# A change to a kernel

A Trainium2 kernel in raw Bass. Each change is traced through the code before it is run; then its result is given, and at the end why.

## The inputs

From the reference program:

~~~python
kernel_name = 'mk_flamingo_gated_d1_seqx_r4_7a1491'
~~~

The reference program's inputs, by name, type and shape:

~~~text
x: float32 [16, 112, 256]
ctx_1024: float32 [16, 375, 256]
mask_Bx1xSxS2_if1: int32 [16, 1, 112, 375]
g_xattn: float32 [1]
g_ffn: float32 [1]
L0_xattn_Wq: float32 [256, 256]
L0_xattn_bq: float32 [256]
L0_xattn_Wo: float32 [256, 256]
L0_xattn_bo: float32 [256]
L0_ffn_rhs: float32 [256, 256]
~~~

## The kernel

This version passes the check below. Parts that the changes do not touch are left out, as marked.

~~~python
from contextlib import ExitStack
from concourse import mybir
F32 = mybir.dt.float32
BF16 = mybir.dt.bfloat16
I32 = mybir.dt.int32
ALU = mybir.AluOpType
ACT = mybir.ActivationFunctionType
AX_X = mybir.AxisListType.X
MASKED = -(2.0 ** 100)
ROUND = 1.5 * 2.0 ** 23
INT8_MAX = 127.0
LN_EPS = 1e-5
# ... lines 13 to 15 left out
HI, MID, LO = 0, 1, 2
Q_PARTS = (HI, HI, HI, MID, MID, LO)
K_PARTS = (HI, MID, LO, HI, MID, HI)
def flamingo_gated_block(nc, x, ctx_t, mask, g_xattn, g_ffn, wq_t, bq, wo_t, bo, rhs_t, out):
    NB, S, D = x.shape
    KEYS = mask.shape[2]
    P = 128
    DC = D // P
    H = 16
    DK = D // H
    HH = H // 2
    KPAD = 384
    KC = KPAD // P
    CHUNK = [min(P, KEYS - c * P) for c in range(KC)]
    G = 4
    NG = H // G
    UNITS = NG * KC
# ... lines 33 to 38 stand in the diff
    GROUPS = ((0, 1), (1, MB)) + tuple((b, b + MB) for b in range(MB, NB, MB))
    with ExitStack() as stack_:
        def sb(name, shape, dt=F32):
# ... lines 42 to 44 left out
        def sem(name):
            return stack_.enter_context(nc.semaphore(name))
        ident = sb("ident", [P, P])
        ident_bf = sb("ident_bf", [P, P], BF16)
        ones = sb("ones", [P, P])
        one_pairs = sb("one_pairs", [P, P])
        ones_bf = sb("ones_bf", [P, 1], BF16)
        wq_sb = sb("wq_sb", [P, DC, D])
# ... lines 53 to 57 left out
        tanh_g = sb("tanh_g", [S, 2])
# ... lines 59 to 66 left out
        scale_row = sb("scale_row", [S, D])
# ... lines 68 to 77 left out
        stats1 = sb("stats1", [S, 6])
# ... lines 79 to 99 left out
        o_t = sb("o_t", [P, NG * S])
        inv_sum = sb("inv_sum", [S, H])
        attn = sb("attn", [S, D])
# ... lines 103 to 108 left out
        centred = sb("centred", [S, D])
# ... lines 110 to 114 left out
        q_low = sb("q_low", [S, D])
        q_round = sb("q_round", [S, D])
        q_int_t = sb("q_int_t", [P, DC, S], BF16)
        ffn = sb("ffn", [S, D])
        final = sb("final", [S, 2, 2, D])
        rows_ps = [bank(f"rows_ps{i}") for i in range(NR)]
# ... lines 121 to 126 stand in the diff
        s_warm = sem("ones_matrix_ready")
        s_gates = sem("gates_loaded")
        s_ident = sem("ident_ready")
        s_const = sem("constants_ready")
        s_ones = [sem(f"ones_rows{i}_written") for i in range(NB4)]
# ... lines 132 to 134 left out
        s_tanh = sem("tanh_ready")
# ... lines 136 to 147 left out
        s_stats1 = sem("stats1_ready")
# ... lines 149 to 155 left out
        s_max = sem("row_max_ready")
# ... lines 157 to 159 left out
        s_pv = sem("pv_done")
        s_o = sem("o_t_copied")
        s_stats2 = sem("stats2_ready")
        s_rstd2 = sem("rstd2_ready")
        s_amax = sem("amax_ready")
# ... lines 165 to 170 stand in the diff
        JOBS = {
            1: [("v0", 2)], 2: [("m1", 0), ("v1", 2)], 3: [("ot", -1)], 4: [("k0", 3)], 5: [("q8", -2)],
# ... lines 173 to 185 stand in the diff
        def jobs_at(t, u):
# ... lines 187 to 197 stand in the diff
        KINDS = sorted({k for k, _ in order})
        s_job = {k: sem(f"job_{k}_ready") for k in KINDS}
        s_read = {k: sem(f"job_{k}_read") for k in KINDS}
        job_at = {job: i for i, job in enumerate(order)}
        def job_bank(kind, b):
            return job_ps[job_at[(kind, b)] % NJ]
        def has(b):
            return 0 <= b < NB
# ... lines 206 to 214 left out
        def _(sp):
            def load_x(j):
                if j >= 2:
                    sp.wait_ge(s_y, 2 * (j - 1))
                    sp.wait_ge(s_xbo, 2 * (j - 1))
                sp.dma_start(x_sb[:, j % 2, :, :], x[2 * j:2 * j + 2].rearrange("b s d -> s b d")
                             ).then_inc(s_x[j % 2], 16)
            def load_ctx(b):
                if b >= NC:
                    sp.wait_ge(s_job["k1"], b - NC + 1)
                sp.dma_start(ctx_sb[:, b % NC, :, :], ctx_t[b]).then_inc(s_ctx[b % NC], 16)
            def load_masks(i):
                bs = slice(*GROUPS[i])
                sp.dma_start(mask_sb[:, bs, :], mask[bs].rearrange("b s k -> s b k")).then_inc(s_mask[i], 16)
            def fill_stack(b, parts, src, dst, landed, part):
                if b >= NB4:
                    sp.wait_ge(s_st, UNITS * (b - NB4 + 1))
# ... lines 232 to 236 left out
            def fill_k(b, part):
                sp.wait_ge((s_khi, s_kmid, s_klo)[part], DC * (b + 1))
                fill_stack(b, K_PARTS, k_part, k_stack, s_kst, part)
            def fill_q(b, part):
                sp.wait_ge((s_qhi, s_qmid, s_qlo)[part], b + 1)
                fill_stack(b, Q_PARTS, q_part, q_stack, s_qst, part)
            def max_rows(b, a):
                sp.wait_ge(s_read[f"m{a}"], b + 1)
                if b >= NB4:
                    sp.wait_ge(s_st, UNITS * (b - NB4 + 1))
                sp.dma_start(q_stack[TERMS:STACK, b % NB4, :, a, :], m_t[:, a, :]).then_inc(s_mrow[a][b % 2], 16)
            load_x(0)
            sp.dma_start(wq_sb[:], wq_t).then_inc(s_wq, 16)
            load_ctx(0)
            sp.dma_start(bq_sb[:], bq).then_inc(s_bq, 16)
            load_ctx(1)
# ... lines 253 to 255 left out
            load_masks(0)
            sp.dma_start(rhs_sb[:], rhs_t).then_inc(s_rhs_w, 16)
            load_masks(1)
# ... lines 259 to 285 stand in the diff
                b = t - 2
                if NB - 2 <= b < NB:
                    sp.wait_ge(s_final, b + 1)
                    sp.dma_start(out[b], final[:, b // 2 % 2, b % 2, :]).then_inc(s_out[b // 2 % 2], 16)
                elif has(b) and b % 2 == 1:
# ... lines 291 to 293 left out
            stores = [16 * len(range(i, NB // 2, 2)) for i in range(2)]
            stores[(NB // 2 - 1) % 2] += 16
# ... lines 296 to 298 left out
        def _(pe):
            def bank_free(kind, b):
                i = job_at[(kind, b)]
                if i >= NJ:
                    k, bb = order[i - NJ]
                    pe.wait_ge(s_read[k], bb + 1)
            def mm(out_, lhs_t, rhs, start=True, stop=True):
                return nc.tensor.matmul(out_, lhs_t, rhs, start=start, stop=stop, skip_group_check=True)
# ... lines 307 to 312 left out
            def v_transpose(b, c):
                pe.wait_ge(s_read["k1"], b + 1)
# ... lines 315 to 318 left out
            def y_transpose(b):
                pe.wait_ge(s_y, b + 1)
                for c in range(DC):
                    ins = nc.tensor.transpose(job_bank("xt", b)[:, c * S:(c + 1) * S],
                                              y_sb[:, c * P:(c + 1) * P], ident[0:S, 0:S])
                return ins
            def q_projection(b):
                pe.wait_ge(s_read["xt"], b + 1)
                for a in range(DC):
                    for c in range(DC):
                        ins = mm(job_bank("qp", b)[:, a * S:(a + 1) * S], wq_sb[:, c, a * P:(a + 1) * P],
                                 y_t[:, c, :], c == 0, c == DC - 1)
                return ins
            def max_transpose(b, a):
                pe.wait_ge(s_mpart, 2 * b + a + 1)
                return nc.tensor.transpose(job_bank(f"m{a}", b)[0:3 * HH, 0:S // 2].bitcast(BF16),
                                           m_part[:, a, :, :].rearrange("q n h -> q (n h)"),
# ... lines 336 to 345 stand in the diff
                    ins = nc.tensor.transpose(job_bank("nt", b)[:, c * S:(c + 1) * S],
                                              attn[:, c * P:(c + 1) * P], ident[0:S, 0:S])
                return ins
            def out_projection(b):
                pe.wait_ge(s_wo, 16)
                pe.wait_ge(s_read["nt"], b + 1)
                for c in range(DC):
                    ins = mm(job_bank("wo", b)[0:S, 0:D], attn_t[:, c, :], wo_sb[:, c, :], c == 0, c == DC - 1)
                return ins
            def q_int_transpose(b):
                pe.wait_ge(s_qround, b + 1)
                for c in range(DC):
                    ins = nc.tensor.transpose(
                        job_bank("q8", b)[:, c * S:(c + 1) * S],
# ... lines 360 to 365 stand in the diff
                return ins
            run = {
                "k0": lambda b: k_projection(b, 0), "k1": lambda b: k_projection(b, 1),
                "v0": lambda b: v_transpose(b, 0), "v1": lambda b: v_transpose(b, 1),
                "v2": lambda b: v_transpose(b, 2), "xt": y_transpose, "qp": q_projection,
                "m0": lambda b: max_transpose(b, 0), "m1": lambda b: max_transpose(b, 1),
                "ot": o_transpose, "nt": attn_transpose, "wo": out_projection,
                "q8": q_int_transpose, "ff": ffn_product,
            }
            def row_scores(b, h):
# ... lines 376 to 378 left out
                r = H * b + h
                if r >= NR:
                    pe.wait_ge(s_max, r - NR + 1)
                mm(rows_ps[r % NR][0:S, 0:KEYS], q_stack[0:TERMS, b % NB4, h % HH, h // HH, :],
                   k_stack[0:TERMS, b % NB4, h % HH, h // HH, 0:KEYS]).then_inc(s_rows, 1)
            def scores_t(n, masked):
# ... lines 385 to 394 left out
                if masked:
                    mm(tile[:, 0:G * S].rearrange("k (j q) -> k j q", j=G), penalty[:, b, c * P:(c + 1) * P],
                       ident_bf[0:S, 0:S].unsqueeze(1).to_broadcast([S, G, S]), True, False)
                for j in range(G):
                    h = G * g + j
                    ins = mm(tile[:, j * S:(j + 1) * S],
                             k_stack[0:STACK, b % NB4, h % HH, h // HH, c * P:(c + 1) * P],
                             q_stack[0:STACK, b % NB4, h % HH, h // HH, :], not masked, not masked or j == G - 1)
                ins.then_inc(s_st, 1)
            def pv(n):
                b, g, c = n // UNITS, n % UNITS // KC, n % KC
                if n % UNITS == 0:
                    pe.wait_ge(s_read["v2"], b + 1)
# ... lines 408 to 415 stand in the diff
            def rhs_transpose(_):
                pe.wait_ge(s_rhs, 1)
                for c in range(DC):
                    for a in range(DC):
                        ins = nc.tensor.transpose(
                            job_bank("rt", 0)[:, (c * D + a * P) // 2:(c * D + (a + 1) * P) // 2].bitcast(BF16),
                            rhs_qt[:, a, c * P:(c + 1) * P], ident_bf[:, :])
                return ins
            def scale_broadcast(_):
                pe.wait_ge(s_diag, 1)
                for a in range(DC):
                    ins = mm(job_bank("sc", 0)[0:S, a * P:(a + 1) * P], ones[:, 0:S], scale_diag[:, a, :])
                return ins
            def sum_penalties(i):
                pe.wait_ge(s_pen, penalties_for(MB * i + 1))
                for b in range(MB * i, MB * (i + 1)):
                    ins = mm(job_bank(f"f{i}", 0)[0:1, 0:KEYS], ones_bf[0:S, 0:1], penalty[:, b, 0:KEYS],
                             b == MB * i, b == MB * (i + 1) - 1)
                return ins
# ... lines 435 to 440 stand in the diff
                    if has(t + 1):
                        for h in heads_in(t, u):
                            row_scores(t + 1, h)
                    if 0 <= n + 1 < UNITS * NB:
                        scores_t(n + 1, masked)
# ... lines 446 to 452 stand in the diff
            for _ in range(WARM_UP):
                mm(st_ps[0][:, 0:P], ones[:, :], ones[:, :])
# ... lines 455 to 457 left out
            for t in PERIODS:
# ... lines 459 to 462 left out
            with pe.If(unmasked):
                for t in PERIODS:
# ... lines 465 to 471 left out
        def _(act):
            step = [0]
            def settle(ins):
                step[0] += 1
                ins.then_inc(s_act, 1)
                act.wait_ge(s_act, step[0])
            def exp(n):
                b, c = n // UNITS, n % KC
                act.wait_ge(s_st, n + 1)
                if n >= NP_:
                    act.wait_ge(s_pv, n - NP_ + 1)
                nc.scalar.activation(p_t[0:CHUNK[c], n % NP_, :], st_ps[n % NT][0:CHUNK[c], 0:G * S],
                                     ACT.Exp).then_inc(s_p, 1)
            def k_copy(b, a):
                act.wait_ge(s_job[f"k{a}"], b + 1)
                if a == 0 and b >= 2:
                    act.wait_ge(s_job["v2"], b - 1)
                    act.wait_ge(s_krest, DC * (b - 1))
                nc.scalar.activation(k32[:, b % 2, a, :], job_bank(f"k{a}", b)[:, 0:KEYS], ACT.Identity,
                                     bias=bq_sb[:, a:a + 1]).then_inc(s_read[f"k{a}"], 1)
            def k_high(b, a):
                if a == 0 and b >= 2:
                    stacked(act, s_kst, b - 2, len(K_PARTS))
                act.wait_ge(s_read[f"k{a}"], b + 1)
                nc.scalar.copy(k_part[:, b % 2, HI, a, 0:KEYS], k32[:, b % 2, a, :]).then_inc(s_khi, 1)
            def v_copy(b, c):
                act.wait_ge(s_job[f"v{c}"], b + 1)
                if b == 0 and c == 0:
                    act.wait_ge(s_const, 3)
                if c == 0 and b >= 4:
                    act.wait_ge(s_pv, UNITS * (b - 3))
                n = CHUNK[c]
                nc.scalar.copy(
                    v_ones[0:n, b % 4, c, :, 0:DK].rearrange("k (a h) d -> k a h d", a=DC),
                    job_bank(f"v{c}", b)[0:n, 0:D].rearrange("k (a d h) -> k a h d", a=DC, d=DK),
                ).then_inc(s_read[f"v{c}"], 1)
            def y_copy(b):
                act.wait_ge(s_job["xt"], b + 1)
                if b >= 1:
                    act.wait_ge(s_job["qp"], b)
                nc.scalar.copy(y_t[:, :, :].rearrange("p c q -> p (c q)"),
                               job_bank("xt", b)[:, 0:DC * S]).then_inc(s_read["xt"], 1)
            def q_copy(b):
                act.wait_ge(s_job["qp"], b + 1)
                if b >= 1:
                    act.wait_ge(s_qrest, b)
                for a in range(DC):
                    ins = nc.scalar.activation(q32[:, a, :], job_bank("qp", b)[:, a * S:(a + 1) * S],
                                               ACT.Identity, bias=bq_scaled[:, a:a + 1], scale=DK ** -0.5)
                ins.then_inc(s_read["qp"], 1)
                act.wait_ge(s_read["qp"], b + 1)
                if b >= 2:
                    stacked(act, s_qst, b - 2, len(Q_PARTS))
                nc.scalar.copy(q_part[:, b % 2, HI, :, :], q32[:, :, :]).then_inc(s_qhi, 1)
            def max_copy(b, a):
                act.wait_ge(s_job[f"m{a}"], b + 1)
                if b >= 1:
                    act.wait_ge(s_mrow[a][(b - 1) % 2], 16 * ((b - 1) // 2 + 1))
# ... lines 530 to 539 stand in the diff
                    act.wait_ge(s_job["wo"], b)
                nc.scalar.copy(attn_t[:, :, :].rearrange("p c q -> p (c q)"),
                               job_bank("nt", b)[:, 0:DC * S]).then_inc(s_read["nt"], 1)
            def q_int_copy(b):
                act.wait_ge(s_job["q8"], b + 1)
                if b >= 1:
                    act.wait_ge(s_job["ff"], b)
                nc.scalar.activation(q_int_t[:, :, :].rearrange("p c q -> p (c q)"), job_bank("q8", b)[:, 0:DC * S],
                                     ACT.Copy, bias=-ROUND).then_inc(s_read["q8"], 1)
            def ones_rows(j, half):
                n = HH // 2
                rows = k_stack[TERMS:STACK, j, n * half:n * (half + 1), :, :].rearrange("p h a n -> p (h a n)")
                pairs = rows.bitcast(F32).rearrange("p (r n) -> p r n", n=P)
                nc.scalar.copy(pairs, one_pairs[TERMS:STACK, :].unsqueeze(1).to_broadcast([3, n * DC * KPAD // 2 // P, P])
                               ).then_inc(s_ones[j], 1)
            act.wait_ge(s_pairs, 1)
            for half in range(2):
                ones_rows(1, half)
            act.wait_ge(s_bq, 16)
            nc.scalar.mul(bq_scaled[:, :], bq_sb[:, :], DK ** -0.5).then_inc(s_bias, 1)
            act.wait_ge(s_bias, 1)
            def gate():
                act.wait_ge(s_gates, 16 * 3)
                nc.scalar.activation(tanh_g[:, :], gates[:, :], ACT.Tanh).then_inc(s_tanh, 1)
                act.wait_ge(s_tanh, 1)
                nc.scalar.activation(bo_row[:, :], bo_row[:, :], ACT.Copy, scale=tanh_g[:, 0:1]).then_inc(s_bo, 1)
            def fill_first_q(part):
                act.wait_ge((s_qhi, s_qmid, s_qlo)[part], 1)
                for i in [i for i, p in enumerate(Q_PARTS) if p == part]:
                    act.dma_start(
# ... lines 570 to 613 stand in the diff
                        max_copy(t, 1)
                    if u == 3 and has(t + 2):
                        v_copy(t + 2, 1)
                    if u == 5 and has(t + 3):
                        k_copy(t + 3, 0)
                    if t == NB and u == 4:
                        attn_copy(t - 1)
                    if u == 6 and has(t - 2):
# ... lines 622 to 631 stand in the diff
                        y_copy(t + 3)
                    if u == 11 and has(t + 3):
                        k_copy(t + 3, 1)
                        k_high(t + 3, 1)
        @block.vector
        def _(dve):
            step = [0]
            def settle(ins):
                step[0] += 1
                ins.then_inc(s_dve, 1)
                dve.wait_ge(s_dve, step[0])
            def max_of_row(b, h):
                r = H * b + h
# ... lines 645 to 649 left out
                nc.vector.tensor_tensor_reduce(
                    out=masked_scores[:, r % NR, :], in0=rows_ps[r % NR][0:S, 0:KEYS],
                    in1=penalty[:, b, 0:KEYS], scale=1.0, scalar=LOWEST, op0=ALU.add, op1=ALU.max,
                    accum_out=row_max[:, b % 2, h:h + 1]).then_inc(s_max, 1)
            def k_mid(b, a):
                dve.wait_ge(s_krest, DC * b + a + 1)
                if a == 0 and b >= 2:
                    stacked(dve, s_kst, b - 2, len(K_PARTS))
                nc.vector.tensor_copy(k_part[:, b % 2, MID, a, 0:KEYS], k_rest[:, a, :]).then_inc(s_kmid, 1)
            def q_mid(b):
                dve.wait_ge(s_qrest, b + 1)
                if b >= 2:
                    stacked(dve, s_qst, b - 2, len(Q_PARTS))
                nc.vector.tensor_copy(q_part[:, b % 2, MID, :, :], q_rest[:, :, :]).then_inc(s_qmid, 1)
            def x_statistics(b):
                dve.wait_ge(s_x[b // 2 % 2], 16 * (b // 4 + 1))
                settle(nc.vector.bn_stats(stats1[:, :], x_sb[:, b // 2 % 2, b % 2, :]))
                if b >= 1:
                    dve.wait_ge(s_rstd1, b)
                    dve.wait_ge(s_y, b)
                nc.vector.bn_aggr(mv1[:, :], stats1[:, :]).then_inc(s_stats1, 1)
            def normalise(b):
                dve.wait_ge(s_stats1, b + 1)
                dve.wait_ge(s_rstd1, b + 1)
                if b >= 1:
                    dve.wait_ge(s_job["xt"], b)
                nc.vector.tensor_scalar(y_sb[:, :], x_sb[:, b // 2 % 2, b % 2, :], mv1[:, 0:1], rstd1[:, 0:1],
                                        ALU.subtract, ALU.mult).then_inc(s_y, 1)
            def make_penalties(i):
                bs = slice(*GROUPS[i])
                dve.wait_ge(s_mask[i], 16)
                nc.vector.tensor_scalar(penalty[:, bs, 0:KEYS], mask_sb[:, bs, :], 0.0, MASKED,
                                        ALU.is_equal, ALU.mult).then_inc(s_pen, 1)
            def lowest_penalty(i):
                dve.wait_ge(s_job[f"f{i}"], 1)
                nc.vector.tensor_reduce(masked_min[:, i:i + 1], job_bank(f"f{i}", 0)[0:1, 0:KEYS], AX_X, ALU.min
                                        ).then_inc(s_read[f"f{i}"], 1)
            def mask_flag():
                for i in range(NB // MB):
                    dve.wait_ge(s_read[f"f{i}"], 1)
                nc.vector.tensor_reduce(lowest_min[:, :], masked_min[:, :], AX_X, ALU.min).then_inc(s_lowest, 1)
                dve.wait_ge(s_lowest, 1)
# ... lines 692 to 704 stand in the diff
                dve.wait_ge(s_job["wo"], b + 1)
                dve.wait_ge(s_xbo, b + 1)
                if b >= 2:
                    dve.wait_ge(s_final, b - 1)
                nc.vector.scalar_tensor_tensor(out=x1[:, b % 2, :], in0=job_bank("wo", b)[0:S, 0:D],
                                               scalar=tanh_g[:, 0:1], in1=x_bo[:, b % 6, :],
                                               op0=ALU.mult, op1=ALU.add).then_inc(s_read["wo"], 1)
                dve.wait_ge(s_read["wo"], b + 1)
                settle(nc.vector.bn_stats(stats2[:, :], x1[:, b % 2, :]))
# ... lines 714 to 717 left out
            def quant_scale_last():
# ... lines 719 to 724 left out
                dve.wait_ge(s_read["ff"], b - 1)
                nc.vector.tensor_scalar(row_scale[:, b % 2:b % 2 + 1], amax_n[:, :], 1.0 / INT8_MAX, None, ALU.mult)
                settle(nc.vector.reciprocal(inv_scale[:, :], amax_n[:, :]))
                nc.vector.tensor_scalar(to_int[:, :], inv_scale[:, :], rstd2[:, 0:1], INT8_MAX,
                                        ALU.mult, ALU.mult).then_inc(s_toint, 1)
            def centre(b):
# ... lines 731 to 733 left out
                settle(nc.vector.tensor_scalar(centred[:, :], x1[:, b % 2, :], mv2[:, 0:1], None, ALU.subtract))
                nc.vector.tensor_reduce(amax[:, :], centred[:, :], AX_X, ALU.max,
                                        apply_absolute_value=True).then_inc(s_amax, 1)
            def round_rows(b):
                dve.wait_ge(s_toint, b + 1)
                settle(nc.vector.tensor_scalar(q_low[:, :], centred[:, :], to_int[:, 0:1], INT8_MAX,
                                               ALU.mult, ALU.min))
                if b >= 1:
                    dve.wait_ge(s_job["q8"], b)
                nc.vector.tensor_scalar(q_round[:, :], q_low[:, :], -INT8_MAX, ROUND,
                                        ALU.max, ALU.add).then_inc(s_qround, 1)
# ... lines 745 to 750 stand in the diff
                                               scalar=row_scale[:, b % 2:b % 2 + 1], in1=scale_row[:, :],
                                               op0=ALU.mult, op1=ALU.mult).then_inc(s_read["ff"], 1)
            def add_up_last():
                b = NB - 1
                dve.wait_ge(s_read["ff"], b + 1)
# ... lines 756 to 760 left out
            def ffn_weight_scale():
                dve.wait_ge(s_rhs_w, 16)
                settle(nc.vector.tensor_reduce(rhs_amax[:, :], rhs_sb[:, :, :], AX_X, ALU.max,
                                               apply_absolute_value=True))
                settle(nc.vector.tensor_scalar(rhs_scale[:, :], rhs_amax[:, :], AMAX_FLOOR, 1.0 / INT8_MAX,
                                               ALU.max, ALU.mult))
                settle(nc.vector.reciprocal(rhs_inv[:, :], rhs_scale[:, :]))
            def ffn_weight_round():
                for a in range(DC):
                    ins = nc.vector.tensor_scalar(rhs_round[:, a, :], rhs_sb[:, a, :], rhs_inv[:, a:a + 1],
                                                  INT8_MAX, ALU.mult, ALU.min)
                settle(ins)
                settle(nc.vector.tensor_scalar(rhs_sb[:, :, :], rhs_round[:, :, :], -INT8_MAX, ROUND,
                                               ALU.max, ALU.add))
            def ffn_weight_int():
                nc.vector.tensor_scalar(rhs_qt[:, :, :], rhs_sb[:, :, :], -ROUND, None, ALU.add).then_inc(s_rhs, 1)
                dve.wait_ge(s_ident, 2)
                for a in range(DC):
# ... lines 779 to 811 stand in the diff
                    if u == 4 and has(t - 1) and t < NB:
                        divide_by_sum(t - 1)
                    if u == 10 and has(t - 1) and t < NB:
                        gated_residual(t - 1)
                    for h in heads:
                        max_of_row(t + 1, h)
# ... lines 818 to 824 stand in the diff
                        divide_by_sum(t - 1)
                    if u == 2 and has(t - 2):
                        round_rows(t - 2)
                    if u == 3 and has(t + 2) and t + 2 >= 2:
                        k_mid(t + 2, 1)
                    if u == 4 and has(t + 2) and t + 2 >= 2:
                        q_mid(t + 2)
                    if u == 4 and t == NB:
# ... lines 833 to 836 left out
                    if u == (6 if t >= 0 else 8) and has(t + 3):
                        normalise(t + 3)
                    if u == 7 and has(t - 2):
                        ffn_scale(t - 2)
                        if t - 2 == NB - 1:
                            add_up_last()
                    if u == 10 and has(t + 3) and t >= 0:
                        k_mid(t + 3, 0)
                    if u == 10 and has(t - 1) and t < NB:
                        spread_of_x1(t - 1)
                    if u == 11 and has(t - 1) and t < NB:
                        centre(t - 1)
                    if (t, u) in PENALTY_UNITS:
                        make_penalties(PENALTY_UNITS[(t, u)])
                    if (t, u) in MIN_UNITS:
# ... lines 852 to 861 stand in the diff
            def settle(ins):
                step[0] += 1
                ins.then_inc(s_pool, 1)
                pool.wait_ge(s_pool, step[0])
            def k_rest_of(b, a):
# ... lines 867 to 870 left out
                nc.gpsimd.tensor_tensor(k_rest[:, a, :], k32[:, b % 2, a, :], k_part[:, b % 2, HI, a, 0:KEYS],
                                        ALU.subtract).then_inc(s_krest, 1)
            def k_low(b, a):
# ... lines 874 to 877 left out
                nc.gpsimd.tensor_tensor(k_part[:, b % 2, LO, a, 0:KEYS], k_rest[:, a, :],
                                        k_part[:, b % 2, MID, a, 0:KEYS], ALU.subtract).then_inc(s_klo, 1)
            def q_rest_of(b):
                pool.wait_ge(s_qhi, b + 1)
                if b >= 1:
                    pool.wait_ge(s_qmid, b)
                    pool.wait_ge(s_qlo, b)
                nc.gpsimd.tensor_tensor(q_rest[:, :, :], q32[:, :, :], q_part[:, b % 2, HI, :, :],
                                        ALU.subtract).then_inc(s_qrest, 1)
            def q_low_of(b):
                pool.wait_ge(s_qrest, b + 1)
                pool.wait_ge(s_qmid, b + 1)
                nc.gpsimd.tensor_tensor(q_part[:, b % 2, LO, :, :], q_rest[:, :, :],
                                        q_part[:, b % 2, MID, :, :], ALU.subtract).then_inc(s_qlo, 1)
            def split_max(b, a):
                pool.wait_ge(s_max, H * b + HH * (a + 1))
                if b >= 1:
                    pool.wait_ge(s_job[f"m{a}"], b)
# ... lines 896 to 904 left out
            def add_bo(b):
                pool.wait_ge(s_bo, 1)
                pool.wait_ge(s_x[b // 2 % 2], 16 * (b // 4 + 1))
                if b >= 6:
                    pool.wait_ge(s_read["wo"], b - 5)
                nc.gpsimd.tensor_tensor(x_bo[:, b % 6, :], x_sb[:, b // 2 % 2, b % 2, :], bo_row[:, :],
                                        ALU.add).then_inc(s_xbo, 1)
            def rstd_of_x(b):
                pool.wait_ge(s_stats1, b + 1)
                if b >= 1:
                    pool.wait_ge(s_y, b)
                settle(nc.gpsimd.tensor_scalar(var1[:, :], mv1[:, 1:2], LN_EPS, 1.0, ALU.add, ALU.mult))
                nc.gpsimd.tensor_tensor(rstd1[:, :], var1[:, :], minus_half[:, :], ALU.pow).then_inc(s_rstd1, 1)
# ... lines 918 to 923 left out
            def quant_scale(b):
# ... lines 925 to 928 left out
                if b >= 2:
                    pool.wait_ge(s_read["ff"], b - 1)
# ... lines 931 to 936 left out
                nc.gpsimd.tensor_tensor(to_int[:, :], inv_scale[:, :], rstd2[:, :], ALU.mult).then_inc(s_toint, 1)
            def add_up(b):
                pool.wait_ge(s_read["ff"], b + 1)
# ... lines 940 to 943 left out
            nc.gpsimd.memset(ones[:, :], 1.0).then_inc(s_warm, 1)
            nc.gpsimd.memset(one_pairs[:, :], TWO_BF16_ONES).then_inc(s_pairs, 1)
            settle(nc.gpsimd.memset(ident[:, :], 0.0))
            nc.gpsimd.affine_select(out=ident[:, :], in_=ident[:, :], compare_op=ALU.not_equal, fill=1.0,
                                    base=0, pattern=[[-1, P]], channel_multiplier=1).then_inc(s_ident, 1)
            pool.wait_ge(s_ident, 1)
            nc.gpsimd.tensor_copy(ident_bf[:, :], ident[:, :]).then_inc(s_ident, 1)
            settle(nc.gpsimd.memset(minus_half[:, :], -0.5))
            settle(nc.gpsimd.memset(ones_bf[:, :], 1.0))
            settle(nc.gpsimd.memset(minus_one[:, :], -1.0))
            settle(nc.gpsimd.memset(k_part[:, :, :, :, KEYS:KPAD].rearrange("p j n a k -> p (j n a) k"), 0.0))
# ... lines 955 to 973 stand in the diff
            add_bo(1)
            k_rest_of(2, 0)
            for t in PERIODS[3:]:
                for u in range(UNITS):
                    if u == 0 and has(t):
                        split_max(t, 1)
                    if u == 0 and has(t - 2) and t - 2 < NB - 1:
# ... lines 981 to 985 left out
                    if u == 2 and has(t + 2):
                        q_rest_of(t + 2)
# ... lines 988 to 1041 left out
~~~

## The check

Each version is built for the chip and then run in the instruction-level simulator with its race detector on. The run must end, and the outputs must be finite and agree with the reference within bounds. A version can fail by a data race, a semaphore race, a deadlock, NaN or inf, wrong values, a read of memory that it has not written, or a refusal by the build. The simulator fills memory that was never written with NaN and refuses most reads of bytes that still belong to an earlier tile. The race detector takes semaphore waits and drains, with what follows from them, as order. Queue order serves between TensorE's matmuls and transposes, except in the row-tile case below; on another engine it does not order a compute instruction's write after an earlier compute instruction's read, whatever the distance. It also counts as data races, when nothing orders them, two engines on one PSUM bank and 32-partition quadrant, reads included; two matmuls from different row tiles of one tiling mode into one bank and quadrant; and two Pool instructions in which different Q7 cores both read or both write the same 16 partitions, the cores being counted from each operand's start partition. A wait on an engine's compute instruction covers its earlier compute instructions. Most reads of SBUF or PSUM bytes last written under another tensor's name are refused, padding included.

## Change 1, to the kernel above

~~~diff
--- before.py
+++ after.py
@@ -33,6 +33,7 @@
     TERMS = DK * len(Q_PARTS)
     STACK = TERMS + 3
     VW = DK + 1
+    O_ROWS = 32 * (G - 1) + VW
     NR, NT, NJ, NP_, NB4 = 3, 2, 2, 6, 4
     MB, NC = 4, 4
     assert NB % MB == 0 and NB % 2 == 0
@@ -121,6 +122,7 @@
         st_ps = [bank(f"st_ps{i}") for i in range(NT)]
         o_ps = bank("o_ps")
         job_ps = [bank(f"job_ps{i}") for i in range(NJ)]
+        ot_last_ps, o_last_ps, warm_ps = rows_ps
         s_wq = sem("wq_loaded")
         s_rhs_w = sem("ffn_weight_loaded")
         s_wo = sem("wo_loaded")
@@ -165,6 +167,8 @@
         s_toint = sem("to_int_ready")
         s_qround = sem("q_rounded")
         s_final = sem("final_ready")
+        s_olast = sem("last_group_copied")
+        s_otlast = sem("last_group_transposed")
         s_dve = sem("vector_step")
         s_act = sem("scalar_step")
         s_pool = sem("gpsimd_step")
@@ -173,13 +177,11 @@
             6: [("v2", 2)], 7: [("nt", -1), ("ff", -2)], 8: [("m0", 1)], 9: [("xt", 3), ("wo", -1)],
             10: [("k1", 3)], 11: [("qp", 3)],
         }
-        FIRST_JOBS = {4: [("xt", 3)], 5: [("k0", 3)], 6: [("qp", 3)], 7: [("k1", 3)]}
-        THIRD_JOBS = {4: [("v0", 2)], 5: [("v1", 2)], 6: [("m0", 1)], 7: [("v2", 2)], 8: [("k0", 3)],
-                      9: [("xt", 3)], 11: [("k1", 3), ("qp", 3)]}
-        SECOND_JOBS = {1: [("k0", 3)], 2: [("k1", 3)], 3: [("xt", 3)], 4: [("qp", 3)],
-                       6: [("v0", 2)], 7: [("v1", 2)], 8: [("v2", 2)]}
-        ONCE_JOBS = {(0, 0): [("f0", 0)], (0, 8): [("f1", 0)], (1, 3): [("f2", 0)], (1, 6): [("f3", 0)],
-                     (2, 0): [("rt", 0)], (2, 4): [("sc", 0)]}
+        FIRST_JOBS = {4: [("xt", 3)], 5: [("k0", 3)], 6: [("qp", 3)], 7: [("k1", 3)], 8: [("xt", 4)], 9: [("qp", 4)]}
+        SECOND_JOBS = {1: [("k0", 3)], 2: [("k1", 3)], 6: [("v0", 2)], 7: [("v1", 2)], 8: [("v2", 2)]}
+        THIRD_JOBS = {4: [("rt", 1)], 5: [("sc", 1)], 6: [("m0", 1)], 7: [("v0", 2)], 8: [("v1", 2), ("v2", 2)],
+                      9: [("k0", 3)], 10: [("k1", 3)], 11: [("xt", 3), ("qp", 3)]}
+        ONCE_JOBS = {(0, 0): [("f0", 0)], (0, 8): [("f1", 0)], (1, 3): [("f2", 0)], (1, 6): [("f3", 0)]}
         PERIODS = range(-3, NB + 2)
         START = PERIODS[0]
         LAST_JOBS = {3: [("ot", -1)], 4: [("nt", -1)], 5: [("wo", -1)], 7: [("q8", -2)], 8: [("ff", -2)]}
@@ -187,11 +189,12 @@
             table = {START: FIRST_JOBS, START + 1: SECOND_JOBS, -1: THIRD_JOBS, NB: LAST_JOBS}.get(t, JOBS)
             return [(k, t + lag) for k, lag in table.get(u, []) if 0 <= t + lag < NB] + ONCE_JOBS.get((t, u), [])
         PENALTY_UNITS = {(-1, 11): 1, (0, 5): 2, (0, 11): 3, (1, 3): 4}
-        MASK_LOADS = {-1: (2,), 0: (3, 4)}
+        MASK_LOADS = {0: (3, 4)}
         MIN_UNITS = ((0, 1), (0, 9), (1, 4), (1, 7))
-        ROWS_UNIT, SCALE_UNIT = (2, 0), (2, 4)
         FIRST_BRANCHED = 2
         WARM_UP = 10
+        KEEP_WARM = {(-2, 8): 6, (NB, 3): 2, (NB, 4): 2, (NB, 8): 12, (NB + 1, 5): 1}
+        LAST_GROUP = UNITS * NB - KC
         ROW_HEADS = (1, 2, 1, 2, 1, 1, 1, 2, 1, 2, 1, 1)
         FIRST_ROW_HEADS = (2, 2, 2, 2, 1, 1, 1, 1, 1, 1, 1, 1)
         order = [job for t in PERIODS for u in range(UNITS) for job in jobs_at(t, u)]
@@ -259,27 +262,35 @@
             fill_q(0, HI)
             for part in (HI, MID, LO):
                 fill_k(0, part)
-            for t in PERIODS:
-                if has(t + 2) and t + 2 >= 1:
+            fill_q(1, HI)
+            load_ctx(2)
+            load_x(1)
+            fill_k(1, HI)
+            fill_q(1, MID)
+            fill_k(1, MID)
+            fill_q(1, LO)
+            max_rows(0, 0)
+            fill_k(1, LO)
+            load_masks(2)
+            load_ctx(3)
+            for t in PERIODS[3:]:
+                if has(t + 2):
                     fill_k(t + 2, HI)
                     fill_q(t + 2, HI)
                 if has(t):
                     max_rows(t, 1)
-                if has(t + 2) and t + 2 >= 1:
+                if has(t + 2):
                     fill_k(t + 2, MID)
                     fill_q(t + 2, MID)
-                if t < 0 and has(t + 1):
-                    max_rows(t + 1, 0)
-                if has(t + 2) and t + 2 >= 1:
                     fill_k(t + 2, LO)
                     fill_q(t + 2, LO)
-                if t >= 0 and has(t + 1):
+                if has(t + 1):
                     max_rows(t + 1, 0)
                 for i in MASK_LOADS.get(t, ()):
                     load_masks(i)
-                if 2 <= t + 4 < NB:
+                if has(t + 4):
                     load_ctx(t + 4)
-                if t % 2 == 0 and 1 <= (t + 4) // 2 < NB // 2:
+                if t % 2 == 0 and (t + 4) // 2 < NB // 2:
                     load_x((t + 4) // 2)
                 if t == 0:
                     sp.dma_start(wo_sb[:], wo_t).then_inc(s_wo, 16)
@@ -336,10 +347,15 @@
                                            ident_bf[0:S, 0:S])
             def o_transpose(b):
                 pe.wait_ge(s_o, b + 1)
-                for g in range(NG):
+                for g in range(NG if b < NB - 1 else NG - 1):
                     ins = nc.tensor.transpose(job_bank("ot", b)[0:S, g * P:(g + 1) * P],
                                               o_t[:, g * S:(g + 1) * S], ident[:, :])
                 return ins
+            def last_group_transpose():
+                pe.wait_ge(s_olast, 1)
+                pe.wait_ge(s_max, H * NB)
+                nc.tensor.transpose(ot_last_ps[0:S, 0:O_ROWS], o_t[0:O_ROWS, (NG - 1) * S:NG * S],
+                                    ident[0:O_ROWS, 0:O_ROWS]).then_inc(s_otlast, 1)
             def attn_transpose(b):
                 pe.wait_ge(s_read["ot"], b + 1)
                 for c in range(DC):
@@ -360,6 +376,8 @@
                         q_round[:, c * P:(c + 1) * P], ident[0:S, 0:S])
                 return ins
             def ffn_product(b):
+                if b == 0:
+                    pe.wait_ge(s_read["rt"], 1)
                 pe.wait_ge(s_read["q8"], b + 1)
                 for c in range(DC):
                     ins = mm(job_bank("ff", b)[0:S, 0:D], q_int_t[:, c, :], rhs_q[:, c, :], c == 0, c == DC - 1)
@@ -408,8 +426,11 @@
                     if b >= 1:
                         pe.wait_ge(s_o, b)
                 pe.wait_ge(s_p, n + 1)
+                if n == LAST_GROUP:
+                    pe.wait_ge(s_max, H * NB)
+                o = o_ps[:, g * S:(g + 1) * S] if n < LAST_GROUP else o_last_ps[:, 0:S]
                 for j in range(G):
-                    ins = mm(o_ps[32 * j:32 * j + VW, g * S:(g + 1) * S],
+                    ins = mm(o[32 * j:32 * j + VW, :],
                              v_ones[0:CHUNK[c], b % 4, c, G * g + j, :],
                              p_t[0:CHUNK[c], n % NP_, j * S:(j + 1) * S], c == 0, c == KC - 1)
                 ins.then_inc(s_pv, 1)
@@ -435,6 +456,9 @@
             run |= {"rt": rhs_transpose, "sc": scale_broadcast,
                     "f0": lambda _: sum_penalties(0), "f1": lambda _: sum_penalties(1),
                     "f2": lambda _: sum_penalties(2), "f3": lambda _: sum_penalties(3)}
+            def keep_warm(count):
+                for _ in range(count):
+                    mm(warm_ps[:, 0:P], ones[:, :], ones[:, :])
             def period(t, masked):
                 for u in range(UNITS):
                     n = UNITS * t + u
@@ -446,7 +470,18 @@
                     for kind, b in jobs_at(t, u):
                         bank_free(kind, b)
                         run[kind](b).then_inc(s_job[kind], 1)
-                    if 0 <= n - 1 < UNITS * NB and (n - 1) % KC == KC - 1:
+                    if t == NB and u == 3:
+                        last_group_transpose()
+                    if (t, u) in KEEP_WARM:
+                        if t >= 0:
+                            pe.wait_ge(s_max, H * NB)
+                        keep_warm(KEEP_WARM[(t, u)])
+                    if n == LAST_GROUP + 1:
+                        for m in range(n - 1 - KC, n):
+                            pv(m)
+                    elif LAST_GROUP < n - 1 < UNITS * NB:
+                        pv(n - 1)
+                    elif 0 <= n - 1 < LAST_GROUP - 1 and (n - 1) % KC == KC - 1:
                         for m in range(n - KC, n):
                             pv(m)
             pe.wait_ge(s_warm, 1)
@@ -530,10 +565,14 @@
                 nc.scalar.copy(m_t[:, a, :], job_bank(f"m{a}", b)[0:3 * HH, 0:S // 2].bitcast(BF16)
                                ).then_inc(s_read[f"m{a}"], 1)
             def o_copy(b):
-                act.wait_ge(s_pv, UNITS * (b + 1))
+                n = NG if b < NB - 1 else NG - 1
+                act.wait_ge(s_pv, UNITS * b + KC * n)
                 if b >= 1:
                     act.wait_ge(s_job["ot"], b)
-                nc.scalar.copy(o_t[:, :], o_ps[:, 0:NG * S]).then_inc(s_o, 1)
+                nc.scalar.copy(o_t[:, 0:n * S], o_ps[:, 0:n * S]).then_inc(s_o, 1)
+            def last_group_copy():
+                act.wait_ge(s_pv, UNITS * NB)
+                nc.scalar.copy(o_t[0:O_ROWS, (NG - 1) * S:NG * S], o_last_ps[0:O_ROWS, 0:S]).then_inc(s_olast, 1)
             def attn_copy(b):
                 act.wait_ge(s_job["nt"], b + 1)
                 if b >= 1:
@@ -570,44 +609,57 @@
                         q_stack[i:TERMS:len(Q_PARTS), 0, :, :, :].rearrange("d h a n -> d (h a n)"),
                         q_part[:, 0, part, :, :].rearrange("p a n -> p (a n)")
                     ).then_inc(s_qst[0], 16)
+            def ffn_weight_rows():
+                act.wait_ge(s_job["rt"], 1)
+                nc.scalar.copy(rhs_q[:, :, :].rearrange("p c n -> p (c n)"),
+                               job_bank("rt", 0)[:, 0:DC * D // 2].bitcast(BF16)).then_inc(s_read["rt"], 1)
+            def ffn_scale_row():
+                act.wait_ge(s_job["sc"], 1)
+                nc.scalar.activation(scale_row[:, :], job_bank("sc", 0)[0:S, 0:D], ACT.Copy, scale=tanh_g[:, 1:2]
+                                     ).then_inc(s_read["sc"], 1)
             y_copy(0)
             k_copy(0, 0)
             k_high(0, 0)
             q_copy(0)
             k_copy(0, 1)
             k_high(0, 1)
+            y_copy(1)
             fill_first_q(MID)
             fill_first_q(LO)
+            q_copy(1)
             k_copy(1, 0)
             k_high(1, 0)
             k_copy(1, 1)
             k_high(1, 1)
-            y_copy(1)
-            q_copy(1)
             for c in range(KC):
                 v_copy(0, c)
             gate()
-            v_copy(1, 0)
-            v_copy(1, 1)
+            ffn_weight_rows()
+            ffn_scale_row()
+            for half in range(2):
+                ones_rows(2, half)
             max_copy(0, 0)
-            v_copy(1, 2)
+            for c in range(KC):
+                v_copy(1, c)
             k_copy(2, 0)
             k_high(2, 0)
-            y_copy(2)
+            k_copy(2, 1)
             for t in PERIODS[3:]:
                 for u in range(UNITS):
                     n = UNITS * t + u
                     if 0 <= n < UNITS * NB:
                         exp(n)
-                    if t in (0, 1) and u in (6, 9):
-                        ones_rows(t + 2, 0 if u == 6 else 1)
+                    if t == 0 and u in (6, 9):
+                        ones_rows(3, 0 if u == 6 else 1)
                     if t == 0 and u == 0:
-                        k_copy(2, 1)
                         k_high(2, 1)
+                        y_copy(2)
                     if u == 0 and has(t + 2):
                         q_copy(t + 2)
                     if u == 1 and has(t - 1):
                         o_copy(t - 1)
+                        if t == NB:
+                            last_group_copy()
                     if u == 1 and has(t + 2):
                         v_copy(t + 2, 0)
                     if u == 2 and has(t):
@@ -622,10 +674,10 @@
                         q_int_copy(t - 2)
                     if u == 6 and has(t + 2):
                         v_copy(t + 2, 2)
+                    if u == 7 and has(t + 3):
+                        k_high(t + 3, 0)
                     if u == 7 and has(t - 1) and t < NB:
                         attn_copy(t - 1)
-                    if u == 7 and has(t + 3):
-                        k_high(t + 3, 0)
                     if u == 8 and has(t + 1):
                         max_copy(t + 1, 0)
                     if u == 9 and has(t + 3):
@@ -692,13 +744,20 @@
                 nc.vector.tensor_scalar(unmasked_flag[:, :], lowest_min[:, :], 0.0, None,
                                         ALU.is_ge).then_inc(s_flag, 1)
             def divide_by_sum(b):
+                n = H if b < NB - 1 else H - G
                 dve.wait_ge(s_job["ot"], b + 1)
-                o = job_bank("ot", b)[0:S, :].rearrange("q (h w) -> q h w", h=H)
-                settle(nc.vector.reciprocal(inv_sum[:, :], o[:, :, DK]))
+                o = job_bank("ot", b)[0:S, 0:32 * n].rearrange("q (h w) -> q h w", h=n)
+                settle(nc.vector.reciprocal(inv_sum[:, 0:n], o[:, :, DK]))
                 if b >= 1:
                     dve.wait_ge(s_job["nt"], b)
-                ins = nc.vector.tensor_tensor(attn[:, :].rearrange("q (h d) -> q h d", h=H), o[:, :, 0:DK],
-                                              inv_sum[:, :].unsqueeze(2).to_broadcast([S, H, DK]), ALU.mult)
+                ins = nc.vector.tensor_tensor(attn[:, 0:n * DK].rearrange("q (h d) -> q h d", h=n), o[:, :, 0:DK],
+                                              inv_sum[:, 0:n].unsqueeze(2).to_broadcast([S, n, DK]), ALU.mult)
+                if b == NB - 1:
+                    dve.wait_ge(s_otlast, 1)
+                    o = ot_last_ps[0:S, 0:32 * G].rearrange("q (h w) -> q h w", h=G)
+                    settle(nc.vector.reciprocal(inv_sum[:, n:H], o[:, :, DK]))
+                    ins = nc.vector.tensor_tensor(attn[:, n * DK:].rearrange("q (h d) -> q h d", h=G), o[:, :, 0:DK],
+                                                  inv_sum[:, n:H].unsqueeze(2).to_broadcast([S, G, DK]), ALU.mult)
                 ins.then_inc(s_read["ot"], 1)
                 dve.wait_ge(s_read["ot"], b + 1)
             def gated_residual(b):
@@ -745,6 +804,8 @@
             def ffn_scale(b):
                 dve.wait_ge(s_job["ff"], b + 1)
                 dve.wait_ge(s_toint, b + 1)
+                if b == 0:
+                    dve.wait_ge(s_read["sc"], 1)
                 if b >= 1:
                     dve.wait_ge(s_final, b)
                 nc.vector.scalar_tensor_tensor(out=ffn[:, :], in0=job_bank("ff", b)[0:S, 0:D],
@@ -779,33 +840,23 @@
                     ins = nc.vector.tensor_scalar(scale_diag[:, a, :], ident[:, :], rhs_scale[:, a:a + 1], None,
                                                   ALU.mult)
                 ins.then_inc(s_diag, 1)
-            def ffn_weight_rows():
-                dve.wait_ge(s_job["rt"], 1)
-                nc.vector.tensor_copy(rhs_q[:, :, :].rearrange("p c n -> p (c n)"),
-                                      job_bank("rt", 0)[:, 0:DC * D // 2].bitcast(BF16)).then_inc(s_read["rt"], 1)
-            def ffn_scale_row():
-                dve.wait_ge(s_job["sc"], 1)
-                dve.wait_ge(s_tanh, 1)
-                nc.vector.tensor_scalar(scale_row[:, :], job_bank("sc", 0)[0:S, 0:D], tanh_g[:, 1:2], None,
-                                        ALU.mult).then_inc(s_read["sc"], 1)
-                dve.wait_ge(s_read["sc"], 1)
             nc.vector.memset(o_ps[:, :], 0.0).then_inc(s_const, 1)
             nc.vector.memset(v_ones[:, :, :, :, DK:VW], 1.0).then_inc(s_const, 1)
             x_statistics(0)
+            x_statistics(1)
             normalise(0)
+            normalise(1)
             nc.vector.memset(k_stack[TERMS:STACK, 0, :, :, :].rearrange("p h a n -> p (h a n)").bitcast(F32), TWO_BF16_ONES
                              ).then_inc(s_ones[0], 2)
             k_mid(0, 0)
             q_mid(0)
-            x_statistics(1)
             make_penalties(0)
+            ffn_weight_scale()
             k_mid(0, 1)
-            normalise(1)
-            ffn_weight_scale()
+            ffn_weight_round()
+            ffn_weight_int()
+            q_mid(1)
             k_mid(1, 0)
-            ffn_weight_round()
-            k_mid(1, 1)
-            ffn_weight_int()
             for t in PERIODS[2:]:
                 for u in range(UNITS):
                     heads = list(heads_in(t, u)) if has(t + 1) else []
@@ -818,7 +869,7 @@
                     if u == (1 if t >= 0 else 5) and has(t + 3):
                         x_statistics(t + 3)
                     if t == -1 and u == 1:
-                        q_mid(1)
+                        k_mid(1, 1)
                     if t == 0 and u == 1:
                         k_mid(2, 0)
                     if u == 1 and t == NB:
@@ -852,10 +903,6 @@
                         lowest_penalty(MIN_UNITS.index((t, u)))
                     if (t, u) == MIN_UNITS[-1]:
                         mask_flag()
-                    if (t, u) == ROWS_UNIT:
-                        ffn_weight_rows()
-                    if (t, u) == SCALE_UNIT:
-                        ffn_scale_row()
         @block.gpsimd
         def _(pool):
             step = [0]
@@ -955,19 +1002,19 @@
             pool.wait_ge(s_ident, 2)
             nc.gpsimd.memset(penalty[:, :, KEYS:KPAD], 0.0).then_inc(s_const, 1)
             rstd_of_x(0)
+            rstd_of_x(1)
             k_rest_of(0, 0)
             q_rest_of(0)
             k_low(0, 0)
             q_low_of(0)
             k_rest_of(0, 1)
             k_low(0, 1)
-            rstd_of_x(1)
+            q_rest_of(1)
+            q_low_of(1)
             k_rest_of(1, 0)
             k_low(1, 0)
             k_rest_of(1, 1)
             k_low(1, 1)
-            q_rest_of(1)
-            q_low_of(1)
             split_max(0, 0)
             rstd_of_x(2)
             add_bo(0)
~~~

### Trace

1. Hunks in order.
- Constants: `O_ROWS = 32 * (G - 1) + VW`.
- Names: `ot_last_ps, o_last_ps, warm_ps = rows_ps`, new names for the three row banks.
- New semaphores `s_olast`, `s_otlast`.
- Job tables: `rt`, `sc` move to t=-1; `xt`, `qp` of b=1 move to t=-3; `v*` of b=1 shift.
- `MASK_LOADS`, `KEEP_WARM`, `LAST_GROUP`; `ROWS_UNIT` and `SCALE_UNIT` go.
- SP: start-up periods are unrolled by hand.
- PE: `o_transpose` shortened for the last b, `last_group_transpose`, a wait in `ffn_product`, `pv` of the last group into `o_last_ps`, `keep_warm`, a new `pv` schedule.
- ACT: `o_copy` split, `last_group_copy`, `ffn_weight_rows` and `ffn_scale_row` moved here, prologue reordered.
- DVE: `divide_by_sum` split, a wait on `s_read["sc"]`, prologue reordered so that both `x_statistics` precede both `normalise`; `q_mid(1)` and `k_mid(1, 1)` trade places.
- Pool: `rstd_of_x(1)` and `q_rest_of(1)`, `q_low_of(1)` come earlier.

2. Sizes. `k_stack` has a = h // HH over DC, so DC = 2, D = 256, DK = 16, VW = 17, O_ROWS = 113. The tables f0 to f3 give NB // MB = 4, so NB = 16. UNITS = 12, LAST_GROUP = 192 - 3 = 189.

3. `pv` schedule. At n = 186 the third arm runs pv 183 to 185 (n-1 = 185 < 188). At n = 189, n-1 = 188 fails `< LAST_GROUP - 1`. At n = 190 the first arm runs `range(186, 190)`. At n = 191 and 192 the second arm runs pv(190) and pv(191). Each unit is run once. Does exp starve? exp(191) needs `s_pv` >= 186, which n = 186 supplies. Closed.

4. Bank reuse at the end. pv(189) writes `rows_ps[1]` after `pe.wait_ge(s_max, H * NB)`, 256, so every DVE read of the row banks is over. `last_group_transpose` and the late `keep_warm` calls hold the same wait. The early one, (-2, 8), precedes any `row_scores`, which begin at t = -1. The bank order between engines closes.

5. Does `last_group_copy` read rows nobody wrote? It reads `o_last_ps[0:113, 0:S]`; pv writes partitions 32j to 32j+16 only. The rest, up to partition 95, was written by `row_scores` into `rows_ps[1][0:S, 0:KEYS]` only as far as S reaches. S comes from `x.shape` and is not looked up here. With S of 96 or more all 113 rows are covered; with S = 64, rows 81 to 95 would not be. This stays open, and it lies at the very end of the run.

6. Split division. The last `o_copy` waits for 12*15 + 9 = 189 and copies three groups; `last_group_copy` waits for 192. Its write of `o_t` comes after the wait on `s_job["ot"]` at 15, so the older transpose is done. DVE reads `ot_last_ps` after `s_otlast`, highest column 96 + 16 = 112, inside the 113 written. `s_read["ot"]` is raised on the last multiply, and a wait on it covers the earlier one. Closed.

7. Moved weight jobs. `rhs_transpose` waits for `s_rhs`, raised by `ffn_weight_int` in the DVE prologue. ACT then copies `rhs_q`, and `ffn_product(0)` waits for `s_read["rt"]`. `scale_row` uses `tanh_g` after `gate()` has waited for `s_tanh`, and `ffn_scale(0)` waits for `s_read["sc"]`. Closed, provided that the DVE prologue gets that far.

8. DVE prologue, by hand. Its new opening:
`x_statistics(0)`, `x_statistics(1)`, `normalise(0)`, `normalise(1)`.
x_statistics(0): waits `s_x[0]` >= 16, runs bn_stats through `settle`, and with b = 0 skips the guarded waits; bn_aggr raises `s_stats1` to 1.
x_statistics(1): `s_x[0]` >= 16 holds already, since 16 * (1 // 4 + 1) = 16. bn_stats runs and settles. Then `if b >= 1:` is true: `dve.wait_ge(s_rstd1, 1)` and `dve.wait_ge(s_y, 1)`.

9. Who raises `s_rstd1`? Pool's `rstd_of_x(0)` waits for `s_stats1` >= 1, which has come, and raises it to 1. That wait opens.

10. Who raises `s_y`? The printed increment is in `normalise`: `ALU.subtract, ALU.mult).then_inc(s_y, 1)`. The name "y" also labels what PE reads in `y_transpose`, which waits for b + 1, so the count is one per normalise. `normalise(0)` is issued on DVE, and it stands after `x_statistics(1)` in the same instruction stream. The Trainium skill says each engine has its own instruction stream and that the Vector queue is strict FIFO, so a later normalise cannot run around the blocked wait. `s_y` stays at 0 and DVE stops.

11. Could another engine lift `s_y`? PE, SP and Pool only wait on it: `pe.wait_ge(s_y, b + 1)`, `sp.wait_ge(s_y, 2 * (j - 1))`, `pool.wait_ge(s_y, b)`. Raising it elsewhere would also break the per-row count. Before the change, `x_statistics(1)` stood after `normalise(0)`, so `s_y` was 1 by then. The guard protects the single `mv1`, which normalise(0) reads and bn_aggr of b = 1 would overwrite; it is real and unchanged, only the calls moved across it.

12. What follows. PE waits in `y_transpose(0)` for `s_y` >= 1; ACT waits in `y_copy(0)` for `s_job["xt"]`. Pool in `rstd_of_x(1)` waits for `s_stats1` >= 2, which the blocked bn_aggr would raise. SP goes on to `fill_q(0, HI)` and waits for `s_qhi`. All five streams stand still.

13. Pool's reordering by itself. `rstd_of_x(1)` waits for `s_y` >= 1 too, before `k_rest_of(0, 0)`. With `normalise(0)` in its old place this would open; here it adds another waiter on the same missing increment.

14. Weighing. The cycle in steps 8 to 10 is met in the first instructions and on every schedule, with no race needed. The open point of step 5 would come only in period NB, which is never reached. No race is visible before the stop: bn_stats of row 1 rewrites `stats1` after bn_aggr(0) has read it with no printed wait between, and the skill says that DVE queue order is not visibility. The guarded waits stand after that write. The race detector could therefore flag this write after read; but the same two instructions in the earlier order had `normalise(0)` between them, whose wait on `s_stats1` supplied the order. That makes a race a second possibility, while the deadlock is certain. The forecast is a hang, with a smaller chance that the `stats1` overlap is reported first.

Verdict before the run: it deadlocks (chance of passing: 3 in 100).

### Result

The version failed with a data race.

~~~text
RaceCondition: Single-core race (core 0)
WRITE(stats1) without proper synchronization with prior op READ(stats1) which is DVE instruction #4, but this WRITE is only synchronized with DVE instructions through #3.
Prior Instruction I-8594 : DVE BNStatsAggregate wait:S[vector_step]>=1 out=[dt.float32@mv1_set:[[2, 112], [1, 2]]] in=[dt.float32@stats1_set:[[6, 112], [1, 6]]]  update:S[stats1_ready]++1
Current Instruction I-8596 : DVE BNStats wait:S[x_loaded0]>=16 out=[dt.float32@stats1_set:[[6, 112], [1, 6]]] in=[dt.float32@x_sb_set+256:[[1024, 112], [1, 256]]]  update:S[vector_step]++1
~~~

## Trying a fix

Step 14 found it: I-8596, the `bn_stats` of `x_statistics(1)`, rewrites `stats1` ordered only through DVE #3, while #4, I-8594, reads it. Restoring `normalise(0)` between them supplies its `s_stats1` wait and also breaks the `s_y` cycle of steps 8 to 10.

~~~diff
--- before.py
+++ after.py
@@ -844,6 +844,6 @@
             nc.vector.memset(v_ones[:, :, :, :, DK:VW], 1.0).then_inc(s_const, 1)
             x_statistics(0)
+            normalise(0)
             x_statistics(1)
-            normalise(0)
             normalise(1)
             nc.vector.memset(k_stack[TERMS:STACK, 0, :, :, :].rearrange("p h a n -> p (h a n)").bitcast(F32), TWO_BF16_ONES
~~~

`normalise(0)` waits for `s_stats1` at 1, which orders the later `bn_stats`, and raises `s_y` for both `x_statistics(1)` and `rstd_of_x(1)`. `normalise(1)` then needs only `xt` of row 0. S is 112 by the message, so step 5's unwritten rows are covered, partition 112 by `pv`. The remaining risk is a hidden cycle or race in the rearranged prologue or tail; the printed counts show none. Chance of passing: 85 in 100.

The patched version passed the check.

The run confirms that the order `x_statistics(0)`, `normalise(0)`, `x_statistics(1)` cures both the race and the hang; it was not run on a chip. The adjacency of the two statistics calls is given up; `normalise(1)` still stands before the `k_stack` memset. The forecast's "needs only `xt` of row 0" is false: `normalise(1)` also waits for `s_stats1` and `s_rstd1` at 2. The other hunks were tested only together.

## Why change 1 failed

The deciding rule is the check's: outside TensorE, queue order does not order a compute instruction's write after an earlier compute instruction's read. Before the change, the wait `dve.wait_ge(s_stats1, b + 1)` in `normalise(0)` protected `stats1`.

The hang has its own rule: a wait placed ahead of its only increment in one in-order stream never opens.

Whether the `stats1` overlap alone corrupts data on a chip is not settled here: the skill's measured stale cases are reads after writes. The failing version would still hang there by the code (not run).

The trace in hindsight. Step 14 went wrong. It says "No race is visible before the stop", then describes exactly the reported pair and calls it only "a second possibility, while the deadlock is certain". It let that certainty decide, without asking which of the two is met first.

Both are certain. In `x_statistics` the line `settle(nc.vector.bn_stats(stats1[:, :], ...` stands before `if b >= 1:`, so the unordered write is issued before the blocking wait. Step 8 walked these lines and recorded that `s_x[0]` >= 16 holds already, but never asked whether anything covered the `bn_aggr` read.

The hang of steps 8 to 12 is real in the code, and the patched version lacks it. Step 13 has Pool waiting on `s_y`; it stops earlier, at `s_stats1` >= 2, as step 12 says. Step 5 closes: the message shows 112 partitions, and `pv` writes 96 to 112, so all 113 rows are covered.

To carry over. When a change moves work away from between two calls that share a single buffer on one engine other than TensorE, check whether the second call's first write to the buffer is preceded by a wait that covers the first call's last read of it, before weighing any wait that comes later in that call. The calls need not be adjacent: distance in the queue supplies no order.
